# A change to a kernel

A Trainium2 kernel in Tile. Each change is traced through the code before it is run; then its result is given, and at the end why.

## The inputs

From the reference program:

~~~python
kernel_name = 'mk_conv_seq_d2_conv_nchw384_70bf76'
~~~

The reference program's inputs, by name, type and shape:

~~~text
x: float32 [8, 384, 32, 32]
L0_conv_w_qkv: float32 [1152, 384]
L0_conv_b_qkv: float32 [1152]
L0_conv_w_proj: float32 [384, 384]
L0_conv_b_proj: float32 [384]
L0_conv_g1: float32 [384]
L0_conv_beta1: float32 [384]
L0_conv_g2: float32 [384]
L0_conv_beta2: float32 [384]
L0_conv_w_fc1: float32 [1536, 384]
L0_conv_b_fc1: float32 [1536]
L0_conv_w_fc2: float32 [384, 1536]
L0_conv_b_fc2: float32 [384]
L1_conv_dw_w: float32 [384, 1, 7, 7]
L1_conv_dw_b: float32 [384]
L1_conv_ln_w: float32 [384]
L1_conv_ln_b: float32 [384]
L1_conv_w1: float32 [384, 1536]
L1_conv_b1: float32 [1536]
L1_conv_grn_gamma: float32 [1536]
L1_conv_grn_beta: float32 [1536]
L1_conv_w2: float32 [1536, 384]
L1_conv_b2: float32 [384]
~~~

## The kernel

This version passes the check below. Parts that the changes do not touch are left out, as marked.

~~~python
import heapq
from contextlib import ExitStack
import concourse.bass as bass
import concourse.tile as tile
from concourse import mybir
from concourse._compat import with_exitstack
from concourse.masks import make_identity
F32 = mybir.dt.float32
AF = mybir.ActivationFunctionType
ALU = mybir.AluOpType
AX = mybir.AxisListType
P = 128
B, C, H, W = 8, 384, 32, 32
N = H * W
CT = C // P
HEADS, HD = 8, 48
NP = HEADS // 2
HID = 4 * C
HT = HID // P
KS, PAD = 7, 3
HP, WP = H + 2 * PAD, W + 2 * PAD
NH = N // 2
KT = N // P
VW = HD + 1
CM = 2
NC = HT // CM
U = 0.857
SCALE = HD ** -0.5
EPS0, EPS1, GRN_EPS = 1e-5, 1e-6, 1e-6
SUM_LOW, SUM_HIGH = 1e-25, 1e25
FORMS = (
# ... lines 32 to 47 left out
ORDER = (0, NP - 1, 1, 2)
DENSE = []
# ... lines 50 to 52 left out
_WIDTHS = [
# ... lines 54 to 61 left out
NVEC = _n
class Flow:
    def __init__(self):
        self.now, self.n, self.due, self.inside = 0.0, 0, [], False
    def pe(self, us):
        self.now += us
        if self.inside:
            return
        self.inside = True
        while self.due and self.due[0][0] <= self.now:
            at, _, chain, paced = heapq.heappop(self.due)
            self._step(chain, at, paced)
        self.inside = False
    def _step(self, chain, at, paced):
        wait = next(chain, None)
        if wait is not None:
            self.n += 1
            heapq.heappush(self.due, ((at if paced else self.now) + wait, self.n, chain, paced))
    def spawn(self, chain, paced=False):
        self._step(chain, self.now, paced)
        return chain
    def finish(self, chain):
        if chain is None:
            return
        self.due = [d for d in self.due if d[2] is not chain]
        heapq.heapify(self.due)
        inside, self.inside = self.inside, True
        for _ in chain:
            pass
        self.inside = inside
# ... lines 92 to 105 left out
):
    nc = tc.nc
    PSUM = bass.MemoryType.PSUM
    const = ctx.enter_context(tc.tile_pool(name="const", bufs=1))
    one = ctx.enter_context(tc.tile_pool(name="one", bufs=1))
    two = ctx.enter_context(tc.tile_pool(name="two", bufs=2))
    three = ctx.enter_context(tc.tile_pool(name="three", bufs=3))
    ring = ctx.enter_context(tc.tile_pool(name="ring", bufs=9))
    small = ctx.enter_context(tc.tile_pool(name="small", bufs=4))
    dram = ctx.enter_context(tc.tile_pool(name="dram", bufs=4, space=bass.MemoryType.DRAM))
    ps_s = ctx.enter_context(tc.tile_pool(name="ps_s", bufs=2, space=PSUM))
    ps_o = ctx.enter_context(tc.tile_pool(name="ps_o", bufs=4, space=PSUM))
    flow = Flow()
    s_fc2 = dram.tile([P, len(FORMS), 4 * P], F32, tag="s_fc2", bufs=1, name="s_fc2")
    s_w2 = dram.tile([P, len(FORMS), 4 * P], F32, tag="s_w2", bufs=1, name="s_w2")
    s_w1 = dram.tile([P, HT // 2, 4, P], F32, tag="s_w1", bufs=1, name="s_w1")
    def half(h):
        return slice(h * NH, (h + 1) * NH)
    def image_of(t, b):
        return t[b] if isinstance(b, int) else t[bass.ds(b, 1)].rearrange("o c n -> (o c) n")
    def load_x(b, tag):
        xt = one.tile([P, CT, N], F32, tag=tag, name=f"{tag}_{b}")
        src = image_of(x, b).rearrange("(c p) n -> p c n", p=P)
        for h in range(2):
            nc.sync.dma_start(out=xt[:, :, half(h)], in_=src[:, :, half(h)])
        return xt
    vec = const.tile([P, NVEC], F32, name="vec")
    wqkv = const.tile([P, 3 * CT * C], F32, name="wqkv")
    wqk_sb = wqkv[:, : 2 * CT * C].rearrange("p (c m o) -> p c m o", c=CT, o=P)
    wv_sb = wqkv[:, 2 * CT * C :].rearrange("p (c o) -> p c o", c=CT)
    wproj_sb = const.tile([P, CT, C], F32, name="wproj_sb")
    ident = const.tile([P, P], F32, name="ident")
    ones = const.tile([P, P], F32, name="ones")
    eps0 = const.tile([P, 1], F32, name="eps0")
    eps1 = const.tile([P, 1], F32, name="eps1")
    pad = const.tile([P, CT, HP, WP], F32, name="pad")
    v = const.tile([P, KT, HEADS * VW + 64 - VW], F32, name="v")
    attn = const.tile([P, NP, NH], F32, name="attn")
    low = const.tile([P, 1], F32, name="low")
    high = const.tile([P, 1], F32, name="high")
    bqk = const.tile([P, 2 * CT], F32, name="bqk")
    bv = const.tile([P, NP], F32, name="bv")
    bout = const.tile([P, CT], F32, name="bout")
    bfc1 = const.tile([P, HT], F32, name="bfc1_f")
    b1 = const.tile([P, HT], F32, name="b1_f")
    b2 = const.tile([P, CT], F32, name="b2_f")
    def col(name, i):
        at, width = VEC[name]
        assert i < width
        return vec[:, at + i : at + i + 1]
    def inner(ct):
        return pad[:, ct, PAD : PAD + H, PAD : PAD + W]
    def image(ap):
        return ap.rearrange("p (h w) -> p h w", h=H)
    def o_tile(name):
        return ps_o.tile([P, NH], F32, tag="o", name=name)
    def weighted(dst, part, name, k):
        if k == 0:
            nc.vector.tensor_scalar(dst, part, col(name, 0), None, ALU.mult)
        else:
            nc.vector.scalar_tensor_tensor(dst, part, col(name, k), dst, ALU.mult, ALU.add)
    def column_sums(ps, i, weights, rows=slice(0, P)):
        nc.tensor.matmul(out=ps[rows, i : i + 1], lhsT=weights, rhs=ones[:, 0:1], start=True, stop=True)
        flow.pe(0.2)
    def columns(name):
        at, width = VEC[name]
        return vec[:, at : at + width]
    class Weights:
        def __init__(self, plan, held=None):
            self.todo = list(plan)
            self.tiles = {}
            self.held, self.owed = held, 0
            for _ in range(9):
                self.load()
        def release(self):
            self.held = None
            owed, self.owed = self.owed, 0
            for _ in range(owed):
                self.load()
        def load(self):
            if self.todo and self.todo[0][0][0] == self.held:
                self.owed += 1
            elif self.todo:
                key, source = self.todo.pop(0)
                t = ring.tile([P, 6 * P], F32, tag="w", name="_".join(str(k) for k in key))
                if source is not None:
                    nc.sync.dma_start(out=t[:, : source.shape[1]], in_=source)
                self.tiles[key] = t.rearrange("p (k o) -> p k o", o=P)
        def at(self, *key):
            return self.tiles[key]
        def used(self, *key):
            del self.tiles[key]
            self.load()
    def chunk(w, c):
        return w[:, c * 6 * P : (c + 1) * 6 * P]
    RAW = ("A11", "A12", "A21", "A22", "A31", "A32")
    def plan_fc1(tag):
        return [((f"fc1_{tag}", c), chunk(wfc1, c)) for c in range(NC)]
    def plan_fc2(tag):
        return [((f"fc2_{tag}", a), chunk(wfc2, c)) for c, a in enumerate(RAW)]
    def block_of(w, m, k):
        at = ((m - 1) * HT + 4 * (k - 1)) * P
        return w[:, at : at + 4 * P]
    def plan_thirds(name, w, sums):
        plan = []
        for i, form in enumerate(FORMS):
            plain = form[0] == "a"
            plan.append(((name, i), block_of(w, int(form[1]), int(form[2])) if plain else sums[:, i, :]))
        return plan
    def plan_fc2_fast(tag):
        return plan_thirds(f"fc2_{tag}", wfc2, s_fc2)
    def plan_w1(tag, fast=True):
        plan = []
        for i in range(NC):
            plan.append(((f"w1_{tag}", i, "A"), chunk(w1, i)))
            if fast:
                plan.append(((f"w1_{tag}", i, "S"), s_w1[:, i, :, :].rearrange("p j o -> p (j o)")))
        return plan
    def plan_w2(tag, fast=True):
        if fast:
            return plan_thirds(f"w2_{tag}", w2, s_w2)
        return [((f"w2_{tag}", a), chunk(w2, c)) for c, a in enumerate(RAW)]
    def linear(lhsT, rhs, nk, name):
        ps = ps_s.tile([P, N], F32, tag="s", name=name)
        for k in range(nk):
            for h in range(2):
                nc.tensor.matmul(
                    out=ps[:, half(h)],
                    lhsT=lhsT(k),
# ... lines 235 to 237 left out
                )
            flow.pe(2 * U)
        return ps
    def linear_half(lhsT, rhs, nk, h, name):
        ps = o_tile(name)
        for k in range(nk):
            nc.tensor.matmul(out=ps, lhsT=lhsT(k), rhs=rhs(k)[:, half(h)], start=(k == 0), stop=(k == nk - 1))
            flow.pe(U)
        return ps
    def accumulate(bank, pairs):
        for k, (lhsT, rhs) in enumerate(pairs):
            nc.tensor.matmul(out=bank, lhsT=lhsT, rhs=rhs, start=k == 0, stop=k == len(pairs) - 1)
            flow.pe(U)
    table = [None]
    def ln_table():
        if table[0] != "ln":
            nc.scalar.preload_act_table_set("natural_log_exp_and_others")
        table[0] = "ln"
    def other_table(dst, src, function, **kw):
        nc.scalar.activation(dst, src, function, **kw)
        table[0] = None
    def layernorm(src, dst, h, eps, g, name, switch, spare=False, spaced=False, slow=1.0):
        cols = h if isinstance(h, slice) else half(h)
        if isinstance(h, slice):
            h = h.start
        width = cols.stop - cols.start
        if spare:
            a, *squares = (attn[:, i, :width] for i in range(4))
            rstd = a
        else:
            a = one.tile([P, NH], F32, tag="ln_a", name=f"{name}_a{h}")[:, :width]
        nc.vector.tensor_tensor(a, src[:, 0, cols], src[:, 1, cols], ALU.add)
        nc.vector.tensor_tensor(a, a, src[:, 2, cols], ALU.add)
        yield 2.6 * slow
        total = o_tile(f"{name}_sum{h}")[:, :width]
        nc.tensor.matmul(out=total, lhsT=ones, rhs=a, start=True, stop=True)
        flow.pe(U * width / NH)
        yield 0.8
        for ct in range(CT):
            nc.vector.scalar_tensor_tensor(dst[:, ct, cols], total, -1.0 / C, src[:, ct, cols], ALU.mult, ALU.add)
        yield 0.8 * slow
        if not spare:
            squares = [three.tile([P, NH], F32, tag="ln_sq", name=f"{name}_sq{h}_{ct}")[:, :width] for ct in range(CT)]
        for ct in range(CT):
            nc.scalar.activation(squares[ct], dst[:, ct, cols], AF.Square)
            if spaced:
                yield 1.7
        yield 0.8 if spaced else 1.8 * slow
        nc.vector.tensor_tensor(squares[0], squares[0], squares[1], ALU.add)
        nc.vector.tensor_tensor(squares[0], squares[0], squares[2], ALU.add)
        yield 1.8 * slow
        var = o_tile(f"{name}_var{h}")[:, :width]
        nc.tensor.matmul(out=var, lhsT=ones, rhs=squares[0], start=True, stop=True)
        flow.pe(U * width / NH)
        yield 0.8
        if not spare:
            rstd = one.tile([P, NH], F32, tag="ln_rstd", name=f"{name}_rstd{h}")[:, :width]
        if switch:
            ln_table()
        nc.scalar.activation(rstd, var, AF.Ln, bias=eps, scale=1.0 / C)
        nc.scalar.activation(rstd, rstd, AF.Exp, scale=-0.5)
        yield (2.6 if switch else 1.2) * slow
        for ct in range(CT):
            nc.vector.scalar_tensor_tensor(dst[:, ct, cols], dst[:, ct, cols], col(g, ct), rstd, ALU.mult, ALU.mult)
    def abreast(*args, parts=(0, 1)):
        chains = [layernorm(*args[:2], h, *args[2:], spare=(h is parts[1])) for h in parts]
        while chains:
            waits = []
            for chain in list(chains):
                wait = next(chain, None)
                if wait is None:
                    chains.remove(chain)
                else:
                    waits.append(wait)
            if waits:
                yield 1.4 * max(waits)
    def both(*args, slow=1.0):
        for h in range(2):
            yield from layernorm(*args[:2], h, *args[2:], slow=slow)
    def pieces(at):
        for i in range(2 * CT):
            own = 16 * i + (16 if i >= CT else 0)
            other = 64 * (i % 2) + HD
            yield at(NP - 1)[own : own + 16], at(i // 2)[other : other + 16]
    def qk(b, xn):
        big = one.tile([P, HT * N], F32, tag="big", name=f"qk_{b}")
        parts = big[:, : 2 * NP * N].rearrange("p (i m n) -> p i m n", i=2, m=NP)
        for m in range(CT):
            for i in range(2):
                at = i * CT + m
                def evict(dst, ps):
                    nc.scalar.activation(dst, ps, AF.Identity, bias=bqk[:, at : at + 1], scale=1.0 if i else SCALE)
                args = lambda k: wqk_sb[:, k, at, :], lambda k: xn[:, k, :], CT
                if (m, i) != (CT - 1, 1):
                    evict(parts[:, i, m, :], linear(*args, f"qk_{b}_{at}"))
        moves = [(own, other) for i in range(2) for own, other in pieces(lambda m: parts[:, i, m, :])]
        for own, other in moves[:-2]:
            nc.sync.dma_start(out=own, in_=other)
        def last_tile():
            for h in range(2):
                evict(parts[:, 1, CT - 1, half(h)], linear_half(*args, h, f"qk_{b}_last_{h}"))
            for own, other in moves[-2:]:
                nc.sync.dma_start(out=own, in_=other)
        return parts[:, 0], parts[:, 1], last_tile
    def heads(t):
        return v[:, t, : HEADS * VW].rearrange("p (h w) -> p h w", w=VW)
    def values(b, xn):
        for t in range(KT):
            ps = o_tile(f"v_{b}_{t}")
            for k in range(CT):
                nc.tensor.matmul(
                    out=ps[:, :C],
                    lhsT=xn[:, k, t * P : (t + 1) * P],
# ... lines 351 to 353 left out
                )
            flow.pe(3 * U * C / NH)
            nc.scalar.copy(heads(t)[:, :, :HD], ps[:, :C].rearrange("p (h d) -> p h d", h=HEADS))
    def proj(b, xt, qh):
        for ct in range(CT):
            ps = o_tile(f"proj_{b}_{qh}_{ct}")
            for m in range(CT):
                nc.tensor.matmul(
                    out=ps,
                    lhsT=wproj_sb[:, m, ct * P : (ct + 1) * P],
                    rhs=attn[:, m, :],
                    start=(m == 0),
                    stop=(m == CT - 1),
                )
            flow.pe(CT * U)
            nc.vector.scalar_tensor_tensor(
                xt[:, ct, half(qh)], ps, bout[:, ct : ct + 1], xt[:, ct, half(qh)], ALU.add, ALU.add
            )
    def average(b, qh, m, outs, sums, backs):
        tag = f"{b}_{qh}_{m}"
        nc.scalar.copy(attn[:, m, :], outs[0])
        yield 0.6
        nc.vector.tensor_tensor(attn[:, m, :], outs[1], attn[:, m, :], ALU.add)
        at = (qh * NP + m) * 8
        part = sums[:, at : at + 8]
        rows = attn[HD : HD + 65 : 64, m, :]
        nc.sync.dma_start(out=part, in_=rows.rearrange("j (a e) -> j a e", e=8))
        yield 2.8
        inv = small.tile([P, 8], F32, tag="inv", name=f"inv_{tag}")
        nc.vector.reciprocal(inv, part)
        back = backs[m] = dram.tile([2, NH], F32, tag=f"back{m}", name=f"back_{tag}")
# ... lines 385 to 387 left out
        while NP - 1 not in backs:
            yield 1.0
        for i, (own, other) in enumerate(pieces(lambda k: attn[:, k, :])):
            if i // 2 == m:
                nc.sync.dma_start(out=other, in_=own)
        yield 2.0
        r = two.tile([P, NH], F32, tag="r", name=f"r_{tag}")
# ... lines 395 to 400 left out
        yield 2.4
        nc.vector.tensor_tensor(attn[:, m, :], attn[:, m, :], r, ALU.mult)
    def attention(b, xt, qT, kT, last_tile, xn, first=None):
        sums = two.tile([P, 2 * NP * 8], F32, tag="sums", name=f"sums_{b}")
        outs, chains, ps, backs = {}, {}, {}, ({}, {})
        def scores(qh, m, t):
            s = ps_s.tile([P, 2, NH], F32, tag="s", name=f"s_{b}_{qh}_{m}_{t}")
            for j in range(2):
                for i in range(2):
                    k0 = t * P + 64 * i
                    nc.tensor.matmul(
                        out=s[64 * i : 64 * i + 64, j, :],
                        lhsT=kT[64 * j : 64 * j + HD, m, k0 : k0 + 64],
# ... lines 414 to 416 left out
                    )
            flow.pe(U)
            p = three.tile([P, 2, NH], F32, tag="p", name=f"p_{b}_{qh}_{m}_{t}")
            nc.scalar.activation(p, s, AF.Exp)
            return p
        def product(qh, m, t, p):
            if t == 0:
                for i in range(2):
                    outs[i] = o_tile(f"o_{b}_{qh}_{m}_{i}")
            for i in range(2):
                keys = slice(64 * i, 64 * i + 64)
                for j in range(2):
                    at = (2 * m + j) * VW
                    nc.tensor.matmul(
                        out=outs[i][64 * j : 64 * j + 64, :],
                        lhsT=v[keys, t, at : at + 64],
                        rhs=p[keys, j, :],
                        start=(t == 0),
                        stop=(t == KT - 1),
                    )
            flow.pe(U)
            if t == KT - 1:
                chains[qh, m] = flow.spawn(average(b, qh, m, dict(outs), sums, backs[qh]))
        steps = [(qh, m, t) for qh in range(2) for m in ORDER for t in range(KT)]
        ln_table()
        ln = None
        for n in range(len(steps) + 2):
            if n == 2:
                last_tile()
            if n < len(steps):
                ps[n] = scores(*steps[n])
            if n >= 2:
                product(*steps[n - 2], ps.pop(n - 2))
            if n - 2 == len(steps) // 2 + 6:
                flow.finish(first)
                for m in (NP - 1, *range(CT)):
                    flow.finish(chains[0, m])
                proj(b, xt, 0)
                ln = flow.spawn(layernorm(xt, xn, 0, eps0, "g2", f"ln2_{b}", False, spaced=True))
        def rest():
            for m in (NP - 1, *range(CT)):
                flow.finish(chains[1, m])
            for seen, op in ((low, ALU.min), (high, ALU.max)):
                ext = small.tile([P, 1], F32, tag="ext", name=f"ext_{b}_{op.name}")
                nc.vector.tensor_reduce(ext, sums, AX.X, op)
                nc.vector.tensor_tensor(seen, seen, ext, op)
            proj(b, xt, 1)
        return ln, rest
    def exact_attention(xt, qT, kT):
        nc.vector.memset(attn, 0.0)
        for qt in range(N // P):
            for m in range(NP):
                for j in range(2):
                    q0 = qt * P
                    head = 2 * m + j
                    rows = slice(64 * j, 64 * j + HD)
                    tag = f"{qt}_{head}"
                    s = ps_s.tile([P, N], F32, tag="s", name=f"xs_{tag}")
                    for h in range(2):
                        nc.tensor.matmul(
                            out=s[:, half(h)], lhsT=qT[rows, m, q0 : q0 + P], rhs=kT[rows, m, half(h)], start=True, stop=True
                        )
                    nmax = small.tile([P, 1], F32, tag="nmax", name=f"xnmax_{tag}")
                    nc.vector.tensor_reduce(nmax, s, AX.X, ALU.max, negate=True)
                    p = three.tile([P, N], F32, tag="p", name=f"xp_{tag}")
                    rsum = small.tile([P, 1], F32, tag="rsum", name=f"xrsum_{tag}")
                    nc.scalar.activation(p, s, AF.Exp, bias=nmax, accum_out=rsum)
                    nc.vector.reciprocal(rsum, rsum)
                    nc.vector.tensor_scalar(p, p, rsum, None, ALU.mult)
                    pT = three.tile([P, KT, P], F32, tag="p", name=f"xpT_{tag}")
                    for g in range(2):
                        ps = ps_o.tile([P, 4, P], F32, tag="o", name=f"xt_{tag}_{g}")
                        for i in range(4):
                            t = 4 * g + i
                            nc.tensor.transpose(ps[:, i, :], p[:, t * P : (t + 1) * P], ident)
                        nc.scalar.copy(pT[:, 4 * g : 4 * g + 4, :], ps)
                    o = o_tile(f"xo_{tag}")
                    orow = slice(64 * j, 64 * j + HD)
                    for t in range(KT):
                        nc.tensor.matmul(
                            out=o[orow, :P],
                            lhsT=v[:, t, head * VW : head * VW + HD],
# ... lines 499 to 501 left out
                        )
                    nc.vector.tensor_copy(attn[orow, m, q0 % NH : q0 % NH + P], o[orow, :P])
            if (qt + 1) * P % NH == 0:
                for own, other in pieces(lambda k: attn[:, k, :]):
                    nc.sync.dma_start(out=other, in_=own)
                proj("x", xt, qt * P // NH)
    def gelu_half(hid, m, h, xn, weights, wname, name):
        w = weights.at(wname, m // CM)[:, m % CM * CT : (m % CM + 1) * CT, :]
        ps = linear_half(lambda k: w[:, k, :], lambda k: xn[:, k, :], CT, h, f"{name}_{h}_{m}")
        other_table(hid[:, m, half(h)], ps, AF.Gelu, bias=bfc1[:, m : m + 1])
    def difference(dst, more, less):
        nc.scalar.mul(dst, less, -1.0)
        nc.gpsimd.dma_start(out=dst, in_=more, accum_op=ALU.add)
    def pad_half(xt, r, n):
        rows = slice(n * H // 2, (n + 1) * H // 2)
        nc.scalar.copy(inner(r)[:, rows, :], xt[:, r, half(n)].rearrange("p (h w) -> p h w", w=W))
    def add_first(xt, r, n, bank):
        dst = xt[:, r, half(n)]
        nc.vector.scalar_tensor_tensor(dst, bank, col("bfc2", r), dst, ALU.add, ALU.add)
    def mlp(b, xt, xn, weights, tag, ln, rest, before_fc2):
        hid = one.tile([P, HT * N], F32, tag="big", name=f"hid_{b}").rearrange("p (m n) -> p m n", m=HT)
        e = [three.tile([P, 2, NH], F32, tag="p", name=f"fc2_e_{b}_{i}") for i in range(2)]
        wa = f"fc1_{tag}"
        flow.finish(ln)
        for m in range(HT):
            gelu_half(hid, m, 0, xn, weights, wa, f"fc1_{b}")
            if m == 3 and rest:
                rest()
                ln = flow.spawn(layernorm(xt, xn, 1, eps0, "g2", f"ln2_{b}", True))
        flow.finish(ln)
        for m in range(HT):
            gelu_half(hid, m, 1, xn, weights, wa, f"fc1_{b}")
# ... lines 534 to 540 left out
        bias = lambda r: col("bfc2", r)
        by_thirds(xt, hid, e, True, weights, f"fc2_{tag}", bias, lambda r, n: pad_half(xt, r, n), f"fc2_{b}")
    def by_thirds(xt, hid, e, made, weights, wname, column, done, name):
# ... lines 544 to 547 left out
        spare = three.tile([P, 2, NH], F32, tag="p", name=f"{name}_spare")
        count = iter(range(len(FORMS)))
        def product(pairs):
            n = next(count)
            if n % 2:
                bank = ps_s.tile([P, 2, NH], F32, tag="s", name=f"{name}_p{n}")[:, 0, :]
            else:
                bank = o_tile(f"{name}_p{n}")
            w = weights.at(wname, n)
            accumulate(bank, [(w[:, k, :], pairs[k // 2][:, k % 2, :]) for k in range(4)])
            weights.used(wname, n)
            return bank
        def copy(dst, bank):
            nc.scalar.copy(dst, bank)
            return dst
        def temporary(key):
            return two.tile([P, NH], F32, tag="r", name=f"{name}_{key}")
        def bias(r, dst, part):
            nc.vector.scalar_tensor_tensor(dst, part, column(r), dst, ALU.add, ALU.add)
        def op(dst, x, y, which=ALU.add):
            nc.vector.tensor_tensor(dst, x, y, which)
        def both_pairs(dst, x, y, which=ALU.add):
            for i in range(2):
                op(dst[i], x[i], y[i], which)
                yield 1.6
        def adding(dst, src):
            for i in range(2):
                nc.gpsimd.dma_start(out=dst[i], in_=src[i], accum_op=ALU.add)
# ... lines 576 to 635 left out
    def mlp_by_halves(b, xt, xn, weights, ln, rest, between):
        hid = one.tile([P, HT * N], F32, tag="big", name=f"hid_{b}").rearrange("p (m n) -> p m n", m=HT)
# ... lines 638 to 658 left out
    def keep(b, xt):
        kept = dram.tile([C, N], F32, tag="kept", name=f"kept_{b}")
        nc.sync.dma_start(out=kept.rearrange("(c p) n -> p c n", p=P), in_=xt)
        return kept
    def convolution(acc, us, slow=0, y0=0, y1=H, ready=tuple(range(CT))):
        done = [0] * CT
        ct, n = None, 0
# ... lines 666 to 680 left out
    def block_differences(acc):
        b11, b12, b21, b22 = (acc[:, s, half(n)] for s in range(2) for n in range(2))
        t1, t2, t3, t4 = (attn[:, i, :] for i in range(4))
        yield 3.0
        for dst, one_, other in ((t1, b12, b11), (t2, b22, t1), (t3, b22, b12), (t4, b21, t2)):
            nc.vector.tensor_tensor(dst, one_, other, ALU.subtract)
            yield 1.2
    def grn_up(b, acc, weights, tag):
        y = one.tile([P, HT * N], F32, tag="big", name=f"y_{b}").rearrange("p (m n) -> p m n", m=HT)
        gx = small.tile([P, HT], F32, tag="gx", name=f"gx_{b}")
# ... lines 691 to 694 left out
        def finish(m):
            other_table(y[:, m, :], y[:, m, :], AF.Gelu, bias=b1[:, m : m + 1])
        def squares(i):
            for m in (i, i + HT // 2):
                waste = spent[i].rearrange("p a n -> p (a n)")
                nc.scalar.activation(waste, y[:, m, :], AF.Square, accum_out=gx[:, m : m + 1])
        for i in range(HT // 2):
# ... lines 702 to 705 left out
            spent[i] = ps_s.tile([P, 2, NH], F32, tag="s", name=f"h_{b}_{i}_5")
            p5 = spent[i][:, 0, :]
            c11, c12, c21, c22 = (y[:, m, half(n)] for m in (i, j) for n in range(2))
            def product(*pairs):
                bank = o_tile(f"h_{b}_{i}")
                accumulate(bank, list(pairs))
                return bank
            def plus(dst, bank, part):
                nc.vector.tensor_tensor(dst, bank, part, ALU.add)
# ... lines 715 to 733 left out
    def grn_up_straight(b, acc, weights, tag):
        y = one.tile([P, HT * N], F32, tag="big", name=f"y_{b}").rearrange("p (m n) -> p m n", m=HT)
        gx = small.tile([P, HT], F32, tag="gx", name=f"gx_{b}")
        for i in range(HT // 2):
            raw = weights.at(f"w1_{tag}", i, "A")
            for m, tiles in ((i, (0, 1, 2)), (i + HT // 2, (5, 3, 4))):
                ps = linear(lambda k: raw[:, tiles[k], :], lambda k: acc[:, k, :], CT, f"h_{b}_{m}")
                other_table(y[:, m, :], ps, AF.Gelu, bias=b1[:, m : m + 1])
                nc.scalar.activation(ps, y[:, m, :], AF.Square, accum_out=gx[:, m : m + 1])
            weights.used(f"w1_{tag}", i, "A")
        return y, gx
    def grn_down_straight(b, y, kept, weights, tag, index, todo):
        rows = [r for r, _ in todo]
        res = []
        def load():
            if len(res) < len(todo):
                r, part = todo[len(res)]
                t = three.tile([P, NH], F32, tag="res", name=f"res_{b}_{r}_{part.start}")[:, : part.stop - part.start]
                nc.sync.dma_start(out=t, in_=kept[r * P : (r + 1) * P, part])
                res.append(t)
        for _ in range(3):
            load()
        for n, (r, part) in enumerate(todo):
# ... lines 757 to 771 left out
    LAST = [slice(i * W, j * W) for i, j in ((0, 13), (13, 22), (22, 32))]
    def places():
        def flat(t):
            return t.rearrange("p c n -> p (c n)")
        na, nb = LAST[0].stop, N - LAST[0].stop
        spans_a = [(flat(one.tile([P, CT, N], F32, tag="xn", name="y_xn")), 6), (flat(v), 6)]
        spans_b = [(flat(one.tile([P, CT, N], F32, tag=tag, name=f"y_{tag}")), 5) for tag in ("x", "acc")]
        spans_b += [(flat(three.tile([P, 2, NH], F32, tag="p", name=f"y_p{i}")), 1) for i in range(2)]
        a = [t[:, i * na : (i + 1) * na] for t, n in spans_a for i in range(n)]
        b = [t[:, i * nb : (i + 1) * nb] for t, n in spans_b for i in range(n)]
        def at(k, part):
            if part.start == 0:
                return a[k]
            return b[k][:, part.start - na : part.stop - na]
        return at
    def last_up(acc, y, n, gx, weights):
        part, wa = LAST[n], f"w1_{B - 1}_{n}"
# ... lines 789 to 800 left out
    def grn_scale(b, gx, weights, tag, y=None):
# ... lines 802 to 806 left out
        mean = small.tile([P, 1], F32, tag="gmean", name=f"gmean_{b}")
# ... lines 808 to 810 left out
        scale = small.tile([P, HT], F32, tag="gscale", name=f"gscale_{b}")
# ... lines 812 to 822 left out
    row_scale = {}
    def scaled(b, w, key, spare=False):
        s = (int(key[2]) - 1) * HT // 2
        if spare:
            for k in range(HT // 2):
                nc.scalar.mul(w[:, k, :], w[:, k, :], row_scale[b][:, s + k : s + k + 1])
            return w
        factors = row_scale[b][:, s : s + HT // 2].unsqueeze(2).to_broadcast((P, HT // 2, P))
        nc.vector.tensor_tensor(w, w, factors, ALU.mult)
        return w
    def load_kept(b, kept):
        t = one.tile([P, CT, N], F32, tag="x", name=f"kept_{b}")
        nc.sync.dma_start(out=t, in_=kept.rearrange("(c p) n -> p c n", p=P))
        return t
    def grn_down(b, y, xt, weights, tag, index):
        e = [three.tile([P, 2, NH], F32, tag="p", name=f"w2_e_{b}_{i}") for i in range(2)]
        def done(r, n):
            nc.sync.dma_start(out=image_of(out, index)[r * P : (r + 1) * P, half(n)], in_=xt[:, r, half(n)])
        by_thirds(xt, y, e, False, weights, f"w2_{tag}", lambda r: b2[:, r : r + 1], done, f"o2_{b}")
    def sequence(*chains):
        for chain in chains:
            yield from chain
    def after(first, chain, us=0):
        if us:
            yield us
        while first is not None and first.gi_frame is not None:
            yield 1.0
        yield from chain
    def load_wqkv():
        nc.scalar.dma_start(out=wv_sb, in_=wv.rearrange("p (c o) -> p c o", c=CT))
        nc.scalar.dma_start(out=wqk_sb, in_=wqk.rearrange("p (c m o) -> p c m o", c=CT, o=P))
    def folds(weights):
        t = two.tile([P, NH], F32, tag="r", name="wv_beta1")[:, :C]
        for k in range(CT):
            weighted(t, wv_sb[:, k, :], "beta1", k)
        u = one.tile([P, CT, N], F32, tag="acc", name="fc1_beta2").rearrange("p c n -> p (c n)")
# ... lines 859 to 878 left out
        for ct in range(CT):
# ... lines 880 to 888 left out
    def prepare(weights):
        def blocks(name):
            t = one.tile([P, CT, N], F32, tag="acc", name=name).rearrange("p c n -> p (c n)")
            return t.rearrange("p (j k o) -> p j k o", j=4, o=P)
        def sums(t):
            a11, a21, a22, a12 = (t[:, j] for j in range(4))
            nc.vector.tensor_tensor(a22, a21, a22, ALU.add)
            nc.vector.tensor_tensor(a21, a11, a21, ALU.subtract)
            nc.vector.tensor_tensor(a11, a22, a11, ALU.subtract)
            nc.vector.tensor_tensor(a12, a12, a11, ALU.subtract)
        order = ("S2", "S3", "S1", "S4")
        def load_blocks(w, name, *which):
            t = one.tile([P, CT, N], F32, tag="acc", name=name).rearrange("p c n -> p (c n)")
            parts = []
            for j, (m, k) in enumerate(which):
                parts.append(t[:, j * 4 * P : (j + 1) * 4 * P])
                nc.gpsimd.dma_start(out=parts[j], in_=block_of(w, m, k))
            return parts
        def spare(name):
            return three.tile([P, NH], F32, tag="res", name=name)
        def sub(dst, x, y):
            nc.vector.tensor_tensor(dst, x, y, ALU.subtract)
        def add(dst, x, y):
            nc.vector.tensor_tensor(dst, x, y, ALU.add)
        def forms(name, w, store):
            def keep_form(i, t):
                nc.gpsimd.dma_start(out=store[:, i, :], in_=t)
# ... lines 916 to 935 left out
            yield 2.0
            nc.vector.tensor_scalar(a12, a12, -1.0, None, ALU.mult)
            keep_form(12, a12)
            nc.vector.tensor_scalar(a23, a23, -1.0, None, ALU.mult)
            keep_form(14, a23)
            a21, a22, a31, a32, a33, a12 = load_blocks(w, f"{name}_b", (2, 1), (2, 2), (3, 1), (3, 2), (3, 3), (1, 2))
            x, y = spare(f"{name}_v"), spare(f"{name}_w")
            nc.gpsimd.dma_start(out=x, in_=block_of(w, 2, 3))
            yield 18.0
            add(x, x, a33)
# ... lines 946 to 957 left out
            keep_form(1, a32)
        yield from forms("fc2", wfc2, s_fc2)
        weights.release()
        t = blocks("w1_sums")
        tiles = w1.rearrange("p (i a o) -> p i a o", a=6, o=P)
        for j, a in enumerate((0, 5, 3, 1)):
            nc.gpsimd.dma_start(out=t[:, j], in_=tiles[:, :, a, :])
        yield 12.0
        sums(t)
        yield 4.0
        for j, key in enumerate(order):
            nc.gpsimd.dma_start(out=s_w1[:, :, int(key[1]) - 1, :], in_=t[:, j])
        for i in range(0, HT // 2, CT):
            t = one.tile([P, CT, N], F32, tag="acc", name=f"w1_lnb_{i}").rearrange("p c n -> p (c n)")
            t = t[:, : CT * 6 * P]
            nc.gpsimd.dma_start(out=t, in_=w1[:, i * 6 * P : (i + CT) * 6 * P])
            t = t.rearrange("p (i a o) -> p i a o", a=6, o=P)
            yield 10.0
            ps = o_tile(f"b1_{i}")
            for r, order in enumerate(((0, 1, 2), (5, 3, 4))):
                dst = t[:, :, order[0], :]
                nc.vector.tensor_scalar(dst, dst, col("lnb", 0), None, ALU.mult)
                for k in (1, 2):
                    nc.vector.scalar_tensor_tensor(dst, t[:, :, order[k], :], col("lnb", k), dst, ALU.mult, ALU.add)
            yield 3.0
            for r, a in enumerate((0, 5)):
                for k in range(CT):
                    column_sums(ps, r * CT + k, t[:, k, a, :])
                m = i + r * HT // 2
                nc.vector.tensor_tensor(b1[:, m : m + CT], ps[:, r * CT : (r + 1) * CT], columns("b1")[:, m : m + CT], ALU.add)
        for r in range(CT):
            t = blocks(f"w2_gbeta_{r}")
            for s in range(2):
                nc.gpsimd.dma_start(out=t[:, s], in_=chunk(w2, 2 * r + s).rearrange("p (k o) -> p k o", o=P))
            yield 8.0
            h = HT // 2
            for s in range(2):
                g = columns("gbeta")[:, s * h : (s + 1) * h].unsqueeze(2).to_broadcast((P, h, P))
                nc.vector.tensor_tensor(t[:, s], t[:, s], g, ALU.mult)
            nc.vector.tensor_tensor(t[:, 0], t[:, 0], t[:, 1], ALU.add)
            for k in range(1, h):
                nc.vector.tensor_tensor(t[:, 0, 0, :], t[:, 0, 0, :], t[:, 0, k, :], ALU.add)
            yield 4.0
            ps = o_tile(f"b2_{r}")
            column_sums(ps, 0, t[:, 0, 0, :])
            nc.vector.tensor_tensor(b2[:, r : r + 1], ps[:, :1], col("b2", r), ALU.add)
        yield from forms("w2", w2, s_w2)
    def main():
        nc.gpsimd.memset(ones, 1.0)
        nc.gpsimd.memset(eps0, EPS0)
        nc.gpsimd.memset(eps1, EPS1)
        xn = load_x(0, "xn")
        nc.scalar.dma_start(out=vec, in_=vecs)
        load_wqkv()
        ln_table()
        flow.finish(abreast(xn, xn, eps0, "g1", "ln1_0", False))
        nc.scalar.dma_start(out=wproj_sb, in_=wproj.rearrange("p (c o) -> p c o", c=CT))
        xt = load_x(0, "x")
        for t in range(KT):
            nc.gpsimd.memset(v[:, t, :], 1.0)
        nc.gpsimd.memset(bv, 0.0)
        nc.gpsimd.memset(pad, 0.0)
        nc.gpsimd.memset(low, 1.0)
        nc.gpsimd.memset(high, 1.0)
        make_identity(nc, ident)
        plan = plan_fc1(0) + plan_fc2_fast(0)
        for b in range(1, B):
            if b < B - 1:
                plan += plan_fc1(b) + plan_fc2_fast(b)
            else:
                for h in range(2):
                    plan += plan_fc1(f"{b}_{h}") + plan_fc2(f"{b}_{h}")
            plan += plan_w1(b - 1, b < B - 1)
            if b == B - 1:
                plan += plan_w1(f"{b}_0", False)
            plan += plan_w2(b - 1, b < B - 1)
        plan += plan_w1(f"{B - 1}_1", False) + plan_w1(f"{B - 1}_2", False)
        plan += plan_w2(f"{B - 2}_b", False)[4:] + plan_w2(B - 1, False)
        weights = Weights(plan, "fc2_0")
        t = three.tile([P, 2, NH], F32, tag="p", name="wqk_beta1").rearrange("p a n -> p (a n)")[:, : 2 * C]
        for k in range(CT):
            weighted(t, wqk_sb[:, k, :, :].rearrange("p m o -> p (m o)"), "beta1", k)
        values(0, xn)
        ps = o_tile("bqk")
        for i in range(2 * CT):
            column_sums(ps, i, t[:, i * P : (i + 1) * P])
        nc.vector.tensor_tensor(bqk, ps[:, : 2 * CT], columns("bqk"), ALU.add)
        nc.vector.tensor_scalar(bqk[:, :CT], bqk[:, :CT], SCALE, None, ALU.mult)
        state = {"xn": xn, "conv": None, "acc": None, "norm1": None, "norm3": None}
        kept = {}
        def start_conv(b, us, slow=0):
            state["acc"] = one.tile([P, CT, N], F32, tag="acc", name=f"acc_{b}")
            state["conv"] = flow.spawn(convolution(state["acc"], us, slow), paced=True)
        def next_norms(b, ln=None):
            if b > 0:
                acc = state["acc"]
                flow.finish(state["conv"])
                norm = abreast(acc, acc, eps1, "lnw", f"ln3_{b - 1}", True)
                norm = sequence(norm, block_differences(acc)) if b < B - 1 else after(ln, norm)
                state["norm3"] = flow.spawn(norm)
            if b + 1 < B:
                xn = state["xn"] = load_x(b + 1, "xn")
                state["norm1"] = flow.spawn(
                    after(state["norm3"], both(xn, xn, eps0, "g1", f"ln1_{b + 1}", True, slow=1.8), 24 if b else 6)
                )
        def next_values(b):
            if b < B:
                flow.finish(state["norm1"])
                values(b, state["xn"])
        last = wqkv[:, : CT * N].rearrange("p (c n) -> p c n", c=CT)
        def last_norm(part, slow):
            return layernorm(last, last, part, eps1, "lnw", f"ln3_{B - 1}", True, slow=slow)
        ready = [], []
        def last_convolution(h, ct, ln=None):
            if ct < 0:
                next_norms(B - 1, ln)
                return
            ready[h].append(ct)
            if ct == 0:
                rows = (LAST[0].stop // W, H) if h else (0, LAST[0].stop // W)
                conv = convolution(last, 0.86 if h else 0.6, 0, *rows, ready[h])
                state["conv"] = flow.spawn(after(state["conv"], conv), paced=True)
                if h == 0:
                    state["norm_a"] = flow.spawn(after(state["conv"], last_norm(LAST[0], 2.0)))
        for b in range(B):
            qT, kT, last_tile = qk(b, state["xn"])
            if b == 0:
                folding = flow.spawn(folds(weights))
                preparing = flow.spawn(after(folding, prepare(weights)))
            xn = one.tile([P, CT, N], F32, tag="xn", name=f"xn2_{b}")
            ln2, rest = attention(b, xt, qT, kT, last_tile, xn, folding if b == 0 else None)
            if b < B - 1:
                mlp(b, xt, xn, weights, b, ln2, rest, lambda: next_norms(b))
            else:
                acc = state["acc"]
                mlp_by_halves(b, xt, xn, weights, ln2, rest, last_convolution)
            kept[b] = keep(b, xt)
            if b + 1 < B:
                acc = state["acc"]
            if b == 0:
                xt = load_x(b + 1, "x")
# ... lines 1099 to 1102 left out
            if b < B - 1:
                xt = load_kept(b - 1, kept.pop(b - 1))
            flow.finish(state["norm3"])
            if b < B - 1:
                y, gx = grn_up(b - 1, acc, weights, b - 1)
                start_conv(b, 1.46 if b == B - 2 else 1.8, 10)
                scale = flow.spawn(grn_scale(b - 1, gx, weights, b - 1, y))
                next_values(b + 1)
                flow.finish(scale)
                grn_down(b - 1, y, xt, weights, b - 1, b - 1)
                xt = load_x(b + 1, "x")
            else:
                norm_b = flow.spawn(after(state["conv"], last_norm(LAST[1], 1.0)))
                norm_c = flow.spawn(after(norm_b, last_norm(LAST[2], 1.2)))
                y, gx = grn_up_straight(b - 1, acc, weights, b - 1)
                scale = flow.spawn(grn_scale(b - 1, gx, weights, b - 1))
                flow.finish(state["norm_a"])
                sums = small.tile([P, CT, HT], F32, tag="gx_last", bufs=1, name="gx_last")
                y_last = places()
                last_up(last, y_last, 0, sums, weights)
                flow.finish(scale)
                halves = lambda k, part: y[:, k, part]
                blocks = [(r, half(n)) for r in range(CT) for n in range(2)]
                args = b - 1, halves, kept[b - 1], weights
                grn_down_straight(*args, b - 1, b - 1, blocks[:-1])
        flow.finish(state["conv"])
        flow.finish(norm_b)
        last_up(last, y_last, 1, sums, weights)
# ... lines 1131 to 1135 left out
        for i in range(1, CT):
            nc.vector.tensor_tensor(gx, gx, sums[:, i, :], ALU.add)
        scale = flow.spawn(grn_scale(B - 1, gx, weights, B - 1))
        grn_down_straight(*args, f"{B - 2}_b", B - 2, blocks[-1:])
        flow.finish(scale)
        blocks = [(r, part) for r in range(CT) for part in LAST]
        grn_down_straight(B - 1, y_last, kept[B - 1], weights, B - 1, B - 1, blocks)
    engines = {nc.tensor.engine, nc.vector.engine, nc.scalar.engine, nc.gpsimd.engine, nc.sync.engine}
    with tc.manual_schedule(engines=engines):
        main()
    def exact_path():
        load_wqkv()
        with tc.For_i(0, B) as b:
# ... lines 1149 to 1156 left out
            xn = one.tile([P, CT, N], F32, tag="xn", name="xn2_x")
# ... lines 1158 to 1161 left out
            acc = one.tile([P, CT, N], F32, tag="acc", name="acc_x")
# ... lines 1163 to 1168 left out
    fine = small.tile([P, 2], F32, tag="fine", name="fine")
# ... lines 1170 to 1174 left out
    again = small.tile([P, 1], mybir.dt.int32, tag="again", name="again")
# ... lines 1176 to 1180 left out
def _vectors(i):
    import numpy as np
    def tiles(a):
        a = np.asarray(a)
        return a.reshape(-1, P).T
    def pairs(a):
        a = np.asarray(a)
        t = np.zeros((NP, 2, 64), a.dtype)
        t[:, :, :HD] = a.reshape(NP, 2, HD)
        return t.reshape(NP, P).T
    bqkv = np.asarray(i["L0_conv_b_qkv"])
    parts = {
        "bqk": np.concatenate([tiles(bqkv[:C][DENSE]), tiles(bqkv[C : 2 * C][DENSE])], 1),
        "bv": pairs(bqkv[2 * C :]),
        "bproj": tiles(i["L0_conv_b_proj"]),
        "g1": tiles(i["L0_conv_g1"]),
        "beta1": tiles(i["L0_conv_beta1"]),
        "g2": tiles(i["L0_conv_g2"]),
# ... lines 1199 to 1211 left out
def _arrays(i):
    import numpy as np
    def rows(a):
        a = np.asarray(a)
        return a.reshape(-1, P, a.shape[1]).transpose(1, 0, 2).reshape(P, -1)
    def columns(a):
        a = np.asarray(a)
        return a.reshape(-1, P, a.shape[1] // P, P).transpose(1, 2, 0, 3).reshape(P, -1)
    def in_pairs(a):
        a = np.asarray(a).reshape(CT, P, 2, HT // 2, P)
        order = ((0, 0), (1, 0), (2, 0), (1, 1), (2, 1), (0, 1))
        return np.stack([a[k, :, r] for k, r in order], 2).reshape(P, -1)
# ... lines 1224 to 1235 left out
def kernel(**inputs):
# ... lines 1237 to 1240 left out
    arrays, args = {}, []
    for name, a in _arrays(inputs).items():
        a = np.ascontiguousarray(a)
        arrays[f"in_{name}"] = a
        args.append(nc.dram_tensor(f"in_{name}", a.shape, mybir.dt.from_np(a.dtype), kind="ExternalInput").ap())
    args.append(nc.dram_tensor("out_y", (B, C, N), F32, kind="ExternalOutput").ap())
# ... lines 1247 to 1251 left out
~~~

## The check

Each version is built for the chip and then run in the instruction-level simulator with its race detector on. The run must end, and the outputs must be finite and agree with the reference within bounds. A version can fail by a data race, a semaphore race, a deadlock, NaN or inf, wrong values, a read of memory that it has not written, or a refusal by the build. The simulator fills memory that was never written with NaN and refuses most reads of bytes that still belong to an earlier tile. Tile gives a tile its slot at its first write; tiles of one tag take their slots in the order in which the code first writes them, while other ready work may be reordered; a deadlock over slots is found when the kernel is built.

## Change 1, to the kernel above

~~~diff
--- before.py
+++ after.py
@@ -256,25 +256,47 @@
     def other_table(dst, src, function, **kw):
         nc.scalar.activation(dst, src, function, **kw)
         table[0] = None
-    def layernorm(src, dst, h, eps, g, name, switch, spare=False, spaced=False, slow=1.0):
+    def token_sums(t, name, fold):
+        width = t.shape[-1]
+        if fold is None:
+            total = o_tile(name)[:, :width]
+            nc.tensor.matmul(out=total, lhsT=ones, rhs=t, start=True, stop=True)
+            flow.pe(U * width / NH)
+            return [(total, slice(0, width))]
+        rows = [slice(0, 64), slice(64, P)]
+        parts = [(fold, slice(0, width))]
+        if fold == "columns":
+            parts = [(j, slice(j * width // 2, (j + 1) * width // 2)) for j in range(2)]
+        for j, cols in parts:
+            nc.gpsimd.dma_start(out=t[rows[j], cols], in_=t[rows[1 - j], cols], accum_op=ALU.add)
+        yield 3.4
+        totals = []
+        for j, cols in parts:
+            total = o_tile(f"{name}_{j}")[:, : cols.stop - cols.start]
+            for i in rows:
+                nc.tensor.matmul(out=total[i, :], lhsT=ones[rows[j], :64], rhs=t[rows[j], cols], start=True, stop=True)
+            flow.pe(U * width / NH / 2)
+            totals.append((total, cols))
+        return totals
+    def layernorm(src, dst, h, eps, g, name, switch, spare=None, spaced=False, slow=1.0, fold=None):
         cols = h if isinstance(h, slice) else half(h)
         if isinstance(h, slice):
             h = h.start
         width = cols.stop - cols.start
         if spare:
-            a, *squares = (attn[:, i, :width] for i in range(4))
+            a, *squares = (t[:, :width] for t in spare())
             rstd = a
         else:
             a = one.tile([P, NH], F32, tag="ln_a", name=f"{name}_a{h}")[:, :width]
         nc.vector.tensor_tensor(a, src[:, 0, cols], src[:, 1, cols], ALU.add)
         nc.vector.tensor_tensor(a, a, src[:, 2, cols], ALU.add)
         yield 2.6 * slow
-        total = o_tile(f"{name}_sum{h}")[:, :width]
-        nc.tensor.matmul(out=total, lhsT=ones, rhs=a, start=True, stop=True)
-        flow.pe(U * width / NH)
+        totals = yield from token_sums(a, f"{name}_sum{h}", fold)
         yield 0.8
         for ct in range(CT):
-            nc.vector.scalar_tensor_tensor(dst[:, ct, cols], total, -1.0 / C, src[:, ct, cols], ALU.mult, ALU.add)
+            for total, part in totals:
+                to, of = dst[:, ct, cols][:, part], src[:, ct, cols][:, part]
+                nc.vector.scalar_tensor_tensor(to, total, -1.0 / C, of, ALU.mult, ALU.add)
         yield 0.8 * slow
         if not spare:
             squares = [three.tile([P, NH], F32, tag="ln_sq", name=f"{name}_sq{h}_{ct}")[:, :width] for ct in range(CT)]
@@ -286,21 +308,27 @@
         nc.vector.tensor_tensor(squares[0], squares[0], squares[1], ALU.add)
         nc.vector.tensor_tensor(squares[0], squares[0], squares[2], ALU.add)
         yield 1.8 * slow
-        var = o_tile(f"{name}_var{h}")[:, :width]
-        nc.tensor.matmul(out=var, lhsT=ones, rhs=squares[0], start=True, stop=True)
-        flow.pe(U * width / NH)
+        totals = yield from token_sums(squares[0], f"{name}_var{h}", fold)
         yield 0.8
         if not spare:
             rstd = one.tile([P, NH], F32, tag="ln_rstd", name=f"{name}_rstd{h}")[:, :width]
         if switch:
             ln_table()
-        nc.scalar.activation(rstd, var, AF.Ln, bias=eps, scale=1.0 / C)
+        for var, part in totals:
+            nc.scalar.activation(rstd[:, part], var, AF.Ln, bias=eps, scale=1.0 / C)
         nc.scalar.activation(rstd, rstd, AF.Exp, scale=-0.5)
         yield (2.6 if switch else 1.2) * slow
         for ct in range(CT):
             nc.vector.scalar_tensor_tensor(dst[:, ct, cols], dst[:, ct, cols], col(g, ct), rstd, ALU.mult, ALU.mult)
-    def abreast(*args, parts=(0, 1)):
-        chains = [layernorm(*args[:2], h, *args[2:], spare=(h is parts[1])) for h in parts]
+    def averages():
+        return [attn[:, i, :] for i in range(4)]
+    def weight_places(name):
+        tiles = [three.tile([P, 2, NH], F32, tag="p", name=f"{name}_{i}") for i in range(2)]
+        return [t[:, j, :] for t in tiles for j in range(2)]
+    def abreast(*args, places=averages, fold=True, factor=1.4):
+        chains = [
+            layernorm(*args[:2], h, *args[2:], spare=places if h else None, fold=h if fold else None) for h in range(2)
+        ]
         while chains:
             waits = []
             for chain in list(chains):
@@ -310,7 +338,7 @@
                 else:
                     waits.append(wait)
             if waits:
-                yield 1.4 * max(waits)
+                yield factor * max(waits)
     def both(*args, slow=1.0):
         for h in range(2):
             yield from layernorm(*args[:2], h, *args[2:], slow=slow)
@@ -452,7 +480,7 @@
                 for m in (NP - 1, *range(CT)):
                     flow.finish(chains[0, m])
                 proj(b, xt, 0)
-                ln = flow.spawn(layernorm(xt, xn, 0, eps0, "g2", f"ln2_{b}", False, spaced=True))
+                ln = flow.spawn(layernorm(xt, xn, 0, eps0, "g2", f"ln2_{b}", False, spaced=True, fold="columns"))
         def rest():
             for m in (NP - 1, *range(CT)):
                 flow.finish(chains[1, m])
@@ -1010,7 +1038,7 @@
         nc.scalar.dma_start(out=vec, in_=vecs)
         load_wqkv()
         ln_table()
-        flow.finish(abreast(xn, xn, eps0, "g1", "ln1_0", False))
+        flow.finish(abreast(xn, xn, eps0, "g1", "ln1_0", False, fold=False))
         nc.scalar.dma_start(out=wproj_sb, in_=wproj.rearrange("p (c o) -> p c o", c=CT))
         xt = load_x(0, "x")
         for t in range(KT):
@@ -1057,9 +1085,10 @@
                 state["norm3"] = flow.spawn(norm)
             if b + 1 < B:
                 xn = state["xn"] = load_x(b + 1, "xn")
-                state["norm1"] = flow.spawn(
-                    after(state["norm3"], both(xn, xn, eps0, "g1", f"ln1_{b + 1}", True, slow=1.8), 24 if b else 6)
-                )
+                name = f"ln1_{b + 1}"
+                places = (lambda: weight_places(name)) if b else averages
+                norm = abreast(xn, xn, eps0, "g1", name, True, places=places, factor=1.8)
+                state["norm1"] = flow.spawn(after(state["norm3"], norm, 28 if b else 6))
         def next_values(b):
             if b < B:
                 flow.finish(state["norm1"])
~~~

### Trace

1. The diff, hunk by hunk.
 - New generator `token_sums`: PSUM tag "o", an accumulating DMA on gpsimd, and 64-row matmuls using `ones[rows[j], :64]`.
 - `layernorm`: `spare` becomes a function returning four places, `fold` is new, and the sum and variance become lists of (bank, columns).
 - `averages` returns the four `attn` slices. `weight_places` returns four halves of two tag "p" tiles (`three`, 3 slots). `abreast` gains `places`, `fold`, `factor` and loses `parts`.
 - The ln2 spawn in `attention` takes `fold="columns"`. The first `abreast` in `main` takes `fold=False`.
 - `next_norms`: norm1 becomes an `abreast` over `attn` (b = 0) or tag "p" (b ≥ 1), with delay 28 instead of 24.

2. Generator mechanics. With `fold is None`, `token_sums` returns before any yield, and `totals = yield from token_sums(...)` receives the returned list. In `abreast`, `fold=h if fold else None` gives 0 and 1. Does the 0 fall into the unfolded path? No: the test is `if fold is None`. `spare=places if h else None` matches the earlier choice of half 1. `a, *squares = (t[:, :width] for t in spare())` unpacks one and three. The lambda's `name` is local to each `next_norms` call, so a late call sees its own value.

3. Arithmetic for fold 0, width 512. The DMA adds `t[64:128]` into `t[0:64]`. Each matmul then contracts 64 rows of ones, M = 64, into `total[0:64]` and `total[64:128]`. All 128 partitions hold the full 128-row sum. Fold 1 mirrors this with rows 64-127 as both destination and contraction rows. Three channel tiles were added beforehand, so -1/C remains the right factor.

4. Arithmetic for "columns". j = 0 writes rows 0-63, columns 0-255, and reads rows 64-127 of those columns. j = 1 writes rows 64-127, columns 256-511, and reads rows 0-63 there. Do the two DMAs touch each other's bytes? Their column ranges are disjoint, so the lost-update warning about accumulating DMAs does not apply between them. `ones[64:128, :64]` and `t[64:128, cols]` share start partition 64, a legal row tile.

5. Operand rules. The accumulating DMA is issued from gpsimd, which is where the Trainium skill's DMA page places accumulation. F32 goes to F32, so no cast arises. Output is 256 or 512 fp32 columns, at most one bank.

6. PSUM. Two matmuls with `start=True` write one bank, but in quadrants 0-1 and 2-3. The Trainium skill's PSUM page limits the `first_mm` clearing to the bank and quadrants written, so neither harms the other. Could different row tiles meet in one bank? Within a tile both matmuls use row tile j; j = 0 and j = 1 have separate `o_tile`s, and the two `abreast` halves also have separate tiles.

7. Bytes left changed by the fold. After it, `a` and `squares[0]` contain mixed sums. `a` is next used as `rstd` only in the spare case, where the Ln activations cover the full width through `rstd[:, part]`. `squares[0]` has no later reader. Vector writes, DMA, matmul and rewrite all go through tiles whose dependencies Tile tracks, which orders the DMA's completion before the matmul.

8. Tag "o", 4 slots, in `attention`. "columns" holds two banks from their matmuls to the step 0.8 later. Two `outs` banks are live. At a new (qh, m), `product` at t = 0 writes two more. Are the old `outs` reads already issued? `average` copies `outs[0]` at spawn and adds `outs[1]` 0.6 later; the next `scores` runs `flow.pe(U)`, 0.857, before `product`. Those reads are therefore issued, and the new `outs` take those slots: 2 + 2 = 4.

9. A fifth bank at b = 0 would come from `prepare` (`b1_{i}`), whose vector read could precede the totals' reads. `flow.finish(first)` drains `folds` just before ln2, and `prepare` then goes through `forms`, with 2.0 and 18.0 among its printed delays, then 12.0, 4.0, 10.0 and 3.0 before its first `column_sums`. ln2's sums lie roughly 20 µs after its spawn, so the windows stay apart.

10. `attn` as norm1's place at b = 0. `rest()` issues `proj(b, xt, 1)`, the last attention read, before `next_norms(0)`. No norm3 exists at b = 0. `next_values(1)` belongs before the next attention; its b = 0 call is in the lines left out. For b ≥ 1, `block_differences` leaves t1..t4 in `attn`, and norm1 uses tag "p" instead, so they are not overwritten.

11. Tag "p" for b ≥ 1. `fc2_e` 0, 1 and `spare` may hold all three slots during fc2. The first write of the `weight_places` tiles comes when norm1 starts: after 28 and after norm3. norm3's round is 2.6+3.4+0.8+0.8+1.8+1.8+3.4+0.8+2.6 = 18.0, times 1.4 = 25.2, plus 3.0 + 4×1.2 = 33.0. Is e finished by about 33? `keep_form(14, ...)` shows at least 15 forms, each 4×0.857 = 3.43, so fc2 lasts at least about 51. If e and `spare` were read later in issue order, the vector write would wait on a release behind itself. The last uses are in the omitted part of `by_thirds`; this cannot be settled, and the longer delay of 28 is not proof.

12. The other end of those tiles: `next_values` finishes norm1 before `grn_down` makes its own e, and the next `scores` comes later, so they cannot be held across. Two totals of norm1 beside `grn_up` banks, formerly one, depend on omitted lines. `block_differences` with two norm3 totals beside `by_thirds` is the same as before in count.

13. Other callers. The omitted `exact_path` may call `both`, which still exists and passes no `spare`. A call using the removed `parts` is not visible. Step 4's DMA traffic on Pool follows program order with earlier-issued producers.

14. Weighing. No printed line shows a wrong value, race or unwritten read. The remaining risk is a slot cycle on tag "p" (or "o") at build. The riskiest new access is the partial-row accumulate followed by 64-row matmuls, closed by `lhsT=ones[rows[j], :64], rhs=t[rows[j], cols]`, which contracts exactly the rows the DMA completed. The forecast is a pass, with a build deadlock as the alternative.

Verdict before the run: it passes the check (chance of passing: 66 in 100).

### Result

The version passed the check. It also gave the right result on a Trainium2 chip.

## Why change 1 passed

A near version deadlocked:

~~~text
DeadlockException: Deadlock detected!
Tile ln1_2_1_3390 (needed by I-3486, InstActivation from kernel.py::304) is waiting for a slot of tag 'p' of pool 'three' (bufs=3); all of that tag's slots are held by ln1_2_0_3387, ln1_2_0_3388, ln1_2_1_3389.
Tile w1_0_5_S_3522 (needed by I-3523, InstDMACopy from kernel.py::192) is waiting for a slot of tag 'w' of pool 'ring' (bufs=9); all of that tag's slots are held by w1_0_1_A_3334, w1_0_1_S_3348, w1_0_2_A_3359, w1_0_2_S_3375, w1_0_3_A_3393, w1_0_3_S_3407, w1_0_4_A_3418, w1_0_4_S_3471, w1_0_5_A_3473.
[cut]
~~~

From that version to this one:

~~~diff
--- before.py
+++ after.py
@@ -270,5 +270,5 @@
         for j, cols in parts:
             nc.gpsimd.dma_start(out=t[rows[j], cols], in_=t[rows[1 - j], cols], accum_op=ALU.add)
-        yield 4.5
+        yield 3.4
         totals = []
         for j, cols in parts:
@@ -324,5 +324,6 @@
         return [attn[:, i, :] for i in range(4)]
     def weight_places(name):
-        return [three.tile([P, 2, NH], F32, tag="p", name=f"{name}_{i}")[:, j, :] for i in range(2) for j in range(2)]
+        tiles = [three.tile([P, 2, NH], F32, tag="p", name=f"{name}_{i}") for i in range(2)]
+        return [t[:, j, :] for t in tiles for j in range(2)]
     def abreast(*args, places=averages, fold=True, factor=1.4):
         chains = [
@@ -1088,5 +1089,5 @@
                 places = (lambda: weight_places(name)) if b else averages
                 norm = abreast(xn, xn, eps0, "g1", name, True, places=places, factor=1.8)
-                state["norm1"] = flow.spawn(after(state["norm3"], norm, 30 if b else 6))
+                state["norm1"] = flow.spawn(after(state["norm3"], norm, 28 if b else 6))
         def next_values(b):
             if b < B:
~~~

The easiest place to break was the home of the spare layernorm half. `a, *squares = (t[:, :width] for t in spare())` needs four places at once, and `three` has `bufs=3` for tag "p".

The passing `weight_places` makes two tiles with `for i in range(2)` and returns both halves of each, `t[:, j, :] for t in tiles for j in range(2)`. Four places therefore take two of the three slots.

The near version called `three.tile(...)` inside the double comprehension, so it made four tiles and used one half of each. Its message shows this: `ln1_2_0_3387`, `ln1_2_0_3388` and `ln1_2_1_3389` hold all slots while `ln1_2_1_3390` waits, needed by an InstActivation. By position the fourth place is `squares[2]`, first written by `AF.Square`. The last uses of the other three are all written after that activation: `squares[1]` is read by the first addition, `squares[0]` also by the second and by the variance's sum, and `a` returns as `rstd`. The first addition does not read `squares[2]`; that it did not run ahead and free a slot is known from the message, and likely comes from the order kept under `tc.manual_schedule(engines=engines)`.

The name ln1_2 fits b = 1, the first trip that takes `weight_places`. The waiting "w" tile is likely a consequence of that stall. The deciding rule, a slot taken at first write and kept until the last use, comes from Tile and the message. The delays 3.4 and 28 also differ, but neither changes four tiles against three slots.

The trace in hindsight. The forecast was right. Step 1 has the deciding count, "four halves of two tag "p" tiles", but no later step tests that two fit in three. Step 11 looks at `fc2_e` and `spare` instead, and step 14 names a slot cycle on tag "p" as a remaining risk, but the DMA fold as the riskiest new access.

Step 9 is false in "ln2's sums lie roughly 20 µs after its spawn": the mean's banks come at 2.6 + 3.4 = 6.0 and only the variance's at 18.7. Step 11 is false in "The first write of the `weight_places` tiles comes when norm1 starts": that holds for the tile of `a` and `squares[0]`, while the tile of `squares[1]` and `squares[2]` is first written later, by `AF.Square`.

Steps 9 to 13 rest on left-out lines; step 9 also guesses that `folds` ends only at `flow.finish(first)`. The pass settles the open slot doubts of steps 11 and 12 for this build, and the chip run supports the fold of steps 3 to 6.

To carry over. When scratch moves into another tag's pool, count the `tile()` calls, not the views returned, and compare the tiles that must be live together with `bufs`. Two halves of one tile cost one slot, while a `tile()` call inside the inner comprehension costs one per half.
